# A change to a kernel

A Trainium2 kernel in raw Bass. Each change is traced through the code before it is run; then its result is given, and at the end why.

## The inputs

From the reference program:

~~~python
kernel_name = 'mk_xattn_ffn_d2_seqx_r4_1cfae7'
~~~

The reference program's inputs, by name, type and shape:

~~~text
x: float32 [4, 512, 512]
ctx_1024: float32 [4, 512, 256]
L0_xattn_Wq: float32 [128, 256]
L0_xattn_bq: float32 [128]
L0_xattn_Wk: float32 [128, 256]
L0_xattn_bk: float32 [128]
L0_ffn_w_router: float32 [512]
L0_ffn_wq: float32 [512, 2048]
L0_ffn_bq: float32 [2048]
L0_ffn_wk: float32 [512, 1024]
L0_ffn_bk: float32 [1024]
L0_ffn_wv: float32 [512, 1024]
L0_ffn_bv: float32 [1024]
L0_ffn_wo: float32 [2048, 512]
L0_ffn_w_gate: float32 [512, 2048]
L0_ffn_w_up: float32 [512, 2048]
L0_ffn_w_down: float32 [2048, 512]
L0_ffn_ln1_w: float32 [512]
L0_ffn_ln2_w: float32 [512]
L1_xattn_Wq: float32 [512, 512]
L1_xattn_bq: float32 [512]
L1_xattn_Wk: float32 [256, 512]
L1_xattn_bk: float32 [512]
L1_xattn_Wv: float32 [256, 512]
L1_xattn_bv: float32 [512]
L1_xattn_Wkv_dca: float32 [256, 1024]
L1_xattn_bkv_dca: float32 [1024]
L1_xattn_qn_w: float32 [32]
L1_xattn_qn_b: float32 [32]
L1_xattn_kn_w: float32 [32]
L1_xattn_kn_b: float32 [32]
L1_xattn_kn_dca_w: float32 [32]
L1_xattn_kn_dca_b: float32 [32]
L1_xattn_Wo: float32 [512, 512]
L1_xattn_bo: float32 [512]
L1_ffn_gate_w: float32 [512, 32]
L1_ffn_w_gate: float32 [32, 512, 352]
L1_ffn_w_up: float32 [32, 512, 352]
L1_ffn_w_down: float32 [32, 352, 512]
L1_ffn_sw_gate: float32 [512, 704]
L1_ffn_sw_up: float32 [512, 704]
L1_ffn_sw_down: float32 [704, 512]
~~~

## The kernel

This version passes the check below. Parts that the changes do not touch are left out, as marked.

~~~python
import math
from contextlib import ExitStack
import numpy as np
import concourse.bass as bass
from concourse import mybir
F32 = mybir.dt.float32
F32R = mybir.dt.float32r
I32 = mybir.dt.int32
U32 = mybir.dt.uint32
ALU = mybir.AluOpType
ACT = mybir.ActivationFunctionType
AX = mybir.AxisListType
P = 128
B, S, D = 4, 512, 512
TOK = B * S
NT = TOK // P
JT = S // P
CC = D // P
CTX = 256
KC = CTX // P
class Core:
# ... lines 22 to 27 stand in the diff
    return made
def end_stage(nc, c):
    with nc.Block() as block:
        @block.gpsimd
        def _(pool):
            nc.clear_and_free_semaphores(c.of_stage)
    c.of_stage = []
class Chain:
    def __init__(self, eng, sem, base=0):
        self.eng, self.sem, self.n, self.base = eng, sem, 0, base
# ... lines 38 to 44 left out
def load_constants(nc, c):
    with ExitStack() as stack:
        ctx_rows = sbuf(nc, stack, "ctx_rows", [P, 2, JT, CTX])
        const_loaded, ctx_even, ctx_odd, turned, copied = sems(
            nc, c, "c_", "const_loaded ctx_even ctx_odd turned copied")
        ctx_loaded = [ctx_even, ctx_odd]
        block = stack.enter_context(nc.Block())
# ... lines 52 to 72 left out
        def _(act):
            for b in range(B):
                act.wait_ge(turned, b + 1)
                for k in range(KC):
                    last = nc.scalar.copy(c.ctxT[:, b, k, :], c.bank[2 * (b % 2) + k][:])
                last.then_inc(copied, 1)
def map_attention(nc, c):
    with ExitStack() as stack:
# ... lines 81 to 94 left out
        w_loaded, w_turned, w_copied = sems(nc, c, "a_", "w_loaded w_turned w_copied")
        x_loaded = sems(nc, c, "a_", " ".join(f"x_loaded{b}" for b in range(B)))
        var_ready, rstd_ready, xln_ready, xln_turned, xlnT_ready = sems(
            nc, c, "a_", "var_ready rstd_ready xln_ready xln_turned xlnT_ready")
        qk_ready, qkT_ready, energy_ready, max_ready, exp_ready, prob_ready = sems(
            nc, c, "a_", "qk_ready qkT_ready energy_ready max_ready exp_ready prob_ready")
        prob_turned, attT_ready, mixed, added, dve_chain = sems(
            nc, c, "a_", "prob_turned attT_ready mixed added dve_chain")
        block = stack.enter_context(nc.Block())
# ... lines 104 to 165 left out
        def _(act):
# ... lines 167 to 176 left out
            def copy_att(b):
                act.wait_ge(prob_turned, b + 1)
                for k in range(CC):
                    last = nc.scalar.copy(attT[:, b % 2, k, :], c.bank[ATT_T[k]][:])
                last.then_inc(attT_ready, 1)
            def copy_xln(b):
                act.wait_ge(xln_turned, b + 1)
                for k in range(CC):
                    last = nc.scalar.copy(xlnT[:, k, :], c.bank[XLN_T[k]][:])
                last.then_inc(xlnT_ready, 1)
            act.wait_ge(w_turned, 1)
            for s in range(2):
                last = nc.scalar.copy(wT[:, s], c.bank[s][:, 0:CTX].rearrange("p (k d) -> p k d", k=KC))
# ... lines 190 to 271 left out
        last = nc.vector.bn_aggr(mv[:, t, :], c.stats[:, t, :])
# ... lines 273 to 275 left out
def token_choice_ffn(nc, c):
    CAP = S // 8
    GROUPS = B * CAP // P
    DH = 128
    HALF = DH // 2
    KVH = 8
    QH = 2
    HEAD_COLS = (QH + 2) * DH
    SLOTS = GROUPS * P
    INNER = 2048
    with ExitStack() as kept:
        slot_hot_T = sbuf(nc, kept, "b_slot_hot_T", [P, NT, P])
        picked = sbuf(nc, kept, "b_picked", [P, GROUPS, D])
        x1 = sbuf(nc, kept, "b_x1", [P, GROUPS, D])
        angle = sbuf(nc, kept, "b_angle", [P, GROUPS, 3, HALF])
        gate = sbuf(nc, kept, "b_gate", [P, GROUPS])
        hT = sbuf(nc, kept, "b_hT", [P, CC, SLOTS])
        ln_w = sbuf(nc, kept, "b_ln_w", [P, 2, CC])
# ... lines 294 to 299 stand in the diff
            rstd = sbuf(nc, stack, "b_rstd", [P, NT])
            w_router = sbuf(nc, stack, "b_w_router", [P, D])
            score = sbuf(nc, stack, "b_score", [P, NT])
            shift = sbuf(nc, stack, "b_shift", [P, NT])
            of_batch = sbuf(nc, stack, "b_of_batch", [B, S])
            left = sbuf(nc, stack, "b_left", [B, S])
            best = sbuf(nc, stack, "b_best", [B, CAP // 8, 8])
            picks = sbuf(nc, stack, "b_picks", [B, S])
            ones = sbuf(nc, stack, "b_ones", [B, S])
# ... lines 309 to 314 left out
            router_loaded, loaded, var_ready, rstd_ready, shift_ready, row_ready, score_ready, scores_turned, ones_set = sems(
                nc, c, "b_", "router_loaded loaded var_ready rstd_ready shift_ready row_ready score_ready scores_turned ones_set")
            slots_found, slots_turned, hot_ready, gathered, hot_turned, chain_dve, gate_ready, gate_exp = sems(
                nc, c, "b_", "slots_found slots_turned hot_ready gathered hot_turned chain_dve gate_ready gate_exp")
            block = stack.enter_context(nc.Block())
            @block.sync
            def _(sp):
                sp.dma_start(w_router[:], c.dram["L0_ffn_w_router"].partition_broadcast(P)).then_inc(router_loaded, 16)
                for dst, src in ((slot_base[:], c.dram["i_slot_base"]), (iota[:], c.dram["i_count"]),
# ... lines 324 to 326 left out
                    sp.dma_start(dst, src, allow_slow_non_contiguous=True).then_inc(loaded, 16)
                for k in range(CC):
                    rows = slice(k * P, (k + 1) * P)
                    for src, at, cols in ((c.dram["L0_ffn_wq"], 0, QH * DH), (c.dram["L0_ffn_wk"], QH * DH, DH),
                                          (c.dram["L0_ffn_wv"], (QH + 1) * DH, DH)):
                        sp.dma_start(w_heads[:, k, :, at:at + cols],
                                     src[rows, :].rearrange("p (h n) -> p h n", n=cols)).then_inc(heads_loaded, 16)
# ... lines 334 to 339 left out
            def _(dve):
# ... lines 341 to 370 left out
                for g in range(GROUPS):
                    last = nc.vector.tensor_copy(gate[:, g:g + 1], c.bank[2 + g][:, DH:DH + 1])
                last.then_inc(gate_ready, 1)
                for g in range(GROUPS):
                    nc.vector.tensor_copy(picked[:, g, :], c.bank[g][:])
                    nc.vector.tensor_copy(x1[:, g, :], c.bank[g][:])
# ... lines 377 to 379 left out
                chain.link(nc.vector.tensor_scalar(gate[:], gate[:], 1.0, None, ALU.add))
                nc.vector.reciprocal(gate[:], gate[:])
            @block.scalar
            def _(act):
# ... lines 384 to 389 left out
                nc.scalar.activation(gate[:], gate[:], ACT.Exp, scale=-1.0).then_inc(gate_exp, 1)
                act.wait_ge(hot_turned, 1)
                for q in range(4):
                    nc.scalar.copy(slot_hot_T[:, 4 * q:4 * q + 4, :], c.bank[4 + q][:].rearrange("p (t s) -> p t s", t=4))
# ... lines 394 to 422 left out
        def rms_turned(stack, pre, row, sq, which):
            ms = sbuf(nc, stack, pre + "ms", [P, GROUPS])
            squared, ms_ready, r_ready, row_ready, turned, hT_ready, chained = sems(
                nc, c, pre, "squared ms_ready r_ready row_ready turned hT_ready chained")
            def on_act(act):
                for g in range(GROUPS):
                    nc.scalar.activation(sq[:, g, :], row[:, g, :], ACT.Square, accum_out=ms[:, g:g + 1]).then_inc(squared, 1)
                act.wait_ge(turned, 1)
                for k in range(CC):
                    last = nc.scalar.mul(hT[:, k, :], c.bank[k // 2][:, (k % 2) * SLOTS:(k % 2 + 1) * SLOTS], ln_w[:, which, k:k + 1])
                last.then_inc(hT_ready, 1)
            def on_dve(dve):
                dve.wait_ge(squared, GROUPS)
                nc.vector.tensor_scalar(ms[:], ms[:], 1.0 / D, 1e-6, ALU.mult, ALU.add).then_inc(ms_ready, 1)
                dve.wait_ge(r_ready, 1)
                for g in range(GROUPS):
                    last = nc.vector.tensor_scalar(sq[:, g, :], row[:, g, :], ms[:, g:g + 1], None, ALU.mult)
                last.then_inc(row_ready, 1)
            def on_pool(pool):
                pool.wait_ge(ms_ready, 1)
                nc.gpsimd.tensor_tensor(ms[:], ms[:], c.minus_half[:, 0:GROUPS], ALU.pow).then_inc(r_ready, 1)
            def on_pe(pe):
                pe.wait_ge(row_ready, 1)
                for k in range(CC):
                    for g in range(GROUPS):
                        last = nc.tensor.transpose(c.bank[k // 2][:, (k % 2) * SLOTS + g * P:(k % 2) * SLOTS + (g + 1) * P],
# ... lines 449 to 455 stand in the diff
            causal = sbuf(nc, stack, "b_causal", [P, GROUPS * SLOTS])
            qkv = sbuf(nc, stack, "b_qkv", [P, 2, GROUPS, HEAD_COLS])
            turn = sbuf(nc, stack, "b_turn", [P, GROUPS, QH + 1, DH])
            qk = sbuf(nc, stack, "b_qk", [P, GROUPS, QH + 1, DH])
            qT = sbuf(nc, stack, "b_qT", [P, QH, SLOTS])
            kT = sbuf(nc, stack, "b_kT", [P, SLOTS])
            prob = sbuf(nc, stack, "b_prob", [P, QH, GROUPS * SLOTS])
            probT = sbuf(nc, stack, "b_probT", [P, GROUPS, QH * SLOTS])
            oT = sbuf(nc, stack, "b_oT", [P, QH * SLOTS])
            nmax = sbuf(nc, stack, "b_nmax", [P, QH * GROUPS])
            rsum = sbuf(nc, stack, "b_rsum", [P, QH * GROUPS])
            wo_even, wo_odd, bias_loaded, projected, biased_ready, qk_ready, qk_turned, qkT_ready = sems(
                nc, c, "b_", "wo_even wo_odd bias_loaded projected biased_ready qk_ready qk_turned qkT_ready")
            scored, max_ready, exp_ready, prob_ready, prob_turned, probT_ready, valued, oT_ready, out_ready, added = sems(
                nc, c, "b_", "scored max_ready exp_ready prob_ready prob_turned probT_ready valued oT_ready out_ready added")
# ... lines 471 to 477 stand in the diff
                for src, at, cols in ((c.dram["L0_ffn_bq"], 0, QH * DH), (c.dram["L0_ffn_bk"], QH * DH, DH),
                                      (c.dram["L0_ffn_bv"], (QH + 1) * DH, DH)):
                    sp.dma_start(bias[:, :, at:at + cols],
                                 src.partition_broadcast(P).rearrange("p (h n) -> p h n", n=cols)).then_inc(bias_loaded, 16)
                sp.dma_start(causal[:], c.dram["i_causal"]).then_inc(bias_loaded, 16)
                for h in range(KVH):
                    if h >= 2:
# ... lines 485 to 490 stand in the diff
            @block.vector
            def _(dve):
                rms_dve(dve)
                dve.wait_ge(bias_loaded, 4 * 16)
                def rotate(h, par):
                    dve.wait_ge(projected, h + 1)
                    for g in range(GROUPS):
                        last = nc.vector.tensor_tensor(qkv[:, par, g, :].unsqueeze(1), c.bank[g][:].unsqueeze(1),
                                                       bias[:, bass.ds(h, 1), :], ALU.add)
                    last.then_inc(biased_ready, 1)
                    dve.wait_ge(biased_ready, h + 1)
                    rows = qkv[:, par, :, 0:(QH + 1) * DH]
                    cos = angle[:, :, 0:1, :].broadcast_to((P, GROUPS, 2 * (QH + 1), HALF))
                    nc.vector.tensor_tensor(qk[:].rearrange("p g h (a d) -> p g (h a) d", a=2),
                                            rows.rearrange("p g (n d) -> p g n d", d=HALF), cos, ALU.mult)
                    for half, which in ((0, 2), (1, 1)):
                        other = rows.rearrange("p g (h a d) -> p g h a d", a=2, d=HALF)[:, :, :, 1 - half, :]
# ... lines 508 to 512 left out
                def add_out(h):
                    dve.wait_ge(out_ready, h + 1)
                    for g in range(GROUPS):
                        last = nc.vector.tensor_tensor(x1[:, g, :], x1[:, g, :], c.bank[6 + g][:], ALU.add)
                    last.then_inc(added, 1)
                def a_head(h, par, first=False, last_head=False):
# ... lines 519 to 529 left out
                    nc.vector.tensor_tensor(flat, flat, rsum[:].unsqueeze(2).broadcast_to((P, QH * GROUPS, SLOTS)),
# ... lines 531 to 538 left out
                with dve.Fori(1, KVH // 2 - 1) as n:
# ... lines 540 to 545 left out
            def _(act):
                rms_act(act)
                with act.Fori(0, KVH) as h:
                    act.wait_ge(qk_turned, h + 1)
                    nc.scalar.copy(qT[:].rearrange("p q s -> p (q s)"), c.bank[2][:])
                    nc.scalar.copy(kT[:], c.bank[3][:, 0:SLOTS]).then_inc(qkT_ready, 1)
                    act.wait_ge(max_ready, h + 1)
                    for n in range(QH * GROUPS):
                        q, g = divmod(n, GROUPS)
                        part = prob[:, q, g * SLOTS:(g + 1) * SLOTS]
                        last = nc.scalar.activation(part, part, ACT.Exp, bias=nmax[:, n:n + 1], accum_out=rsum[:, n:n + 1])
                    last.then_inc(exp_ready, 1)
                    act.wait_ge(prob_turned, h + 1)
                    for n in range(GROUPS):
                        last = nc.scalar.copy(probT[:, n, :], c.bank[4 + n][:])
                    last.then_inc(probT_ready, 1)
                    act.wait_ge(valued, h + 1)
                    nc.scalar.copy(oT[:], c.bank[2][:]).then_inc(oT_ready, 1)
            @block.tensor
            def _(pe):
                rms_pe(pe)
                pe.wait_ge(heads_loaded, 3 * CC * 16)
                def project(h, first=False):
                    if not first:
                        pe.wait_ge(biased_ready, h)
                    for g in range(GROUPS):
                        for k in range(CC):
                            last = nc.tensor.matmul(c.bank[g][:], hT[:, k, g * P:(g + 1) * P], w_heads[:, k, bass.ds(h, 1), :],
                                                    start=(k == 0), stop=(k == CC - 1))
                    last.then_inc(projected, 1)
                def out(h, par, loads, first=False):
# ... lines 577 to 580 left out
                    for g in range(GROUPS):
                        for q in range(QH):
                            last = nc.tensor.matmul(c.bank[6 + g][:], oT[:, q * SLOTS + g * P:q * SLOTS + (g + 1) * P],
                                                    w_o[:, par, q, :], start=(q == 0), stop=(q == QH - 1))
                    last.then_inc(out_ready, 1)
                def a_head(h, par, loads=1, first=False, second=False, last_head=False):
# ... lines 587 to 589 left out
                    for g in range(GROUPS):
                        for q in range(QH):
                            nc.tensor.transpose(c.bank[2][:, q * SLOTS + g * P:q * SLOTS + (g + 1) * P], qk[:, g, q, :], c.ident[:])
# ... lines 593 to 595 left out
                    for q in range(QH):
                        for g in range(GROUPS):
                            last = nc.tensor.matmul(c.bank[4 + q][:, g * SLOTS:(g + 1) * SLOTS], qT[:, q, g * P:(g + 1) * P],
# ... lines 599 to 605 left out
                    for q in range(QH):
                        for g in range(GROUPS):
                            for n in range(GROUPS):
                                last = nc.tensor.transpose(c.bank[4 + n][:, q * SLOTS + g * P:q * SLOTS + (g + 1) * P],
                                                           prob[:, q, g * SLOTS + n * P:g * SLOTS + (n + 1) * P], c.ident[:])
                    last.then_inc(prob_turned, 1)
                    pe.wait_ge(probT_ready, h + 1)
                    for n in range(GROUPS):
                        last = nc.tensor.matmul(c.bank[2][:], qkv[:, par, n, (QH + 1) * DH:(QH + 2) * DH], probT[:, n, :],
                                                start=(n == 0), stop=(n == GROUPS - 1))
                    last.then_inc(valued, 1)
                project(0, first=True)
                a_head(0, 0, first=True)
                a_head(1, 1, second=True)
                with pe.Fori(1, KVH // 2 - 1) as n:
                    a_head(n * 2, 0, n)
                    a_head(n * 2 + 1, 1, n + 1)
                a_head(KVH - 2, 0, KVH // 2 - 1)
                a_head(KVH - 1, 1, KVH // 2, last_head=True)
# ... lines 625 to 665 stand in the diff
                chain.link(nc.vector.tensor_tensor(x1[:], x1[:], picked[:], ALU.subtract))
                for g in range(GROUPS):
                    last = nc.vector.tensor_scalar(x1[:, g, :], x1[:, g, :], gate[:, g:g + 1], None, ALU.mult)
                last.then_inc(diff_ready, 1)
                for t in range(NT):
                    dve.wait_ge(spread, t + 1)
                    nc.vector.tensor_tensor(c.X[:, t, :], c.X[:, t, :], c.bank[t % 8][:], ALU.add).then_inc(landed, 1)
                    if t > 0:
                        row_stats(nc, dve, c, t - 1, landed, t)
# ... lines 675 to 724 stand in the diff
                        pe.wait_ge(landed, t - 7)
                    nc.tensor.matmul(c.bank[t % 8][:], slot_hot_T[:, t, :], x1[:, t // (NT // GROUPS), :],
                                     start=True, stop=True).then_inc(spread, 1)
X_H = 16
X_HD = D // X_H
X_LAST = 16
def project_heads(nc, c):
    H, HD, LAST = X_H, X_HD, X_LAST
    MAIN = S - LAST
    SCALE = HD ** -0.5
    with ExitStack() as stack:
# ... lines 736 to 746 left out
        rows = sbuf(nc, stack, "x_rows", [P, JT, D])
# ... lines 748 to 756 left out
        q_loaded, loaded, kv_loaded, affine_loaded, var_ready, rstd_ready, rows_ready, rows_turned, rowsT_ready, ctx_ready = sems(
            nc, c, "x_", "q_loaded loaded kv_loaded affine_loaded var_ready rstd_ready rows_ready rows_turned rowsT_ready ctx_ready")
        q_weights_ready, kv_weights_ready, q_done, kv_done, q_copied, k_copied, hvar_ready, hrstd_ready, squared, dve_chain = sems(
            nc, c, "x_", "q_weights_ready kv_weights_ready q_done kv_done q_copied k_copied hvar_ready hrstd_ready squared dve_chain")
        q_scaled, k_scaled, zeroed, stored_even, stored_odd = sems(
            nc, c, "x_", "q_scaled k_scaled zeroed stored_even stored_odd")
        stored = [stored_even, stored_odd]
        block = stack.enter_context(nc.Block())
# ... lines 765 to 769 left out
        def _(sp):
            end = slice(P - LAST, P)
# ... lines 772 to 774 left out
            for dst, src in (
# ... lines 776 to 779 left out
                sp.dma_start(dst, src).then_inc(loaded, 16)
# ... lines 781 to 787 left out
            for n, at, rows_, name in ((0, 0, slice(0, P), "qn_w"), (0, 1, slice(0, P), "qn_b"),
                                       (1, 0, slice(0, P), "kn_w"), (1, 1, slice(0, P), "kn_b"),
                                       (2, 0, slice(0, P - LAST), "kn_w"), (2, 1, slice(0, P - LAST), "kn_b"),
                                       (2, 0, end, "kn_dca_w"), (2, 1, end, "kn_dca_b")):
                sp.dma_start(affine[rows_, n, at, :], c.dram["L1_xattn_" + name].partition_broadcast(
# ... lines 793 to 800 left out
        def _(pool):
# ... lines 802 to 805 left out
            with pool.Fori(0, B) as b:
# ... lines 807 to 811 left out
        def _(dve):
            chain = Chain(dve, dve_chain)
            norm_rows_into(nc, dve, chain, c, mv, rstd, var_ready, rstd_ready, 1e-5)
            def write_rows(b):
                for j in range(JT):
                    t = b * JT + j
                    last = nc.vector.tensor_scalar(rows[:, j, :], c.X[:, t, :], mv[:, t, 0:1], rstd[:, t:t + 1],
                                                   ALU.subtract, ALU.mult)
# ... lines 820 to 824 left out
            def finish(b, a, tile, scaled):
# ... lines 826 to 828 left out
                for at, op in enumerate((ALU.mult, ALU.add)):
                    if a == 0:
                        last = nc.vector.tensor_tensor(heads, heads, affine[:, 0, at, :].unsqueeze(1).broadcast_to((P, JT * H, HD)), op)
                    else:
                        most = tile[:, 0:JT - 1, :].rearrange("p j (h d) -> p (j h) d", d=HD)
                        nc.vector.tensor_tensor(most, most, affine[:, 1, at, :].unsqueeze(1).broadcast_to((P, (JT - 1) * H, HD)), op)
                        end = by_head(tile[:, JT - 1, :])
                        last = nc.vector.tensor_tensor(end, end, affine[:, 2, at, :].unsqueeze(1).broadcast_to((P, H, HD)), op)
                    if at == 0:
# ... lines 838 to 884 left out
        def _(act):
            for b in range(B):
# ... lines 887 to 890 left out
                nc.scalar.copy(ctx_last[:, :, P - LAST:P], c.ctxT[:, b, :, MAIN:S]).then_inc(ctx_ready, 1)
# ... lines 892 to 938 left out
E_ = 32
TOPK = 6
EG = 4
EPG = E_ // EG
M = 352
# ... lines 944 to 950 left out
def hold_routing(nc, c, stack):
# ... lines 952 to 957 left out
    c.w_gate = sbuf(nc, stack, "f_w_gate", [P, CC, E_])
    c.iota = sbuf(nc, stack, "f_iota", [P, E_])
    c.part = sbuf(nc, stack, "f_part", [P, 1])
# ... lines 961 to 963 left out
    at = 0
# ... lines 965 to 987 left out
class Choice:
# ... lines 989 to 993 left out
        self.hot, self.member, self.rows = c.hot[:, :, of, :], c.member[:, of, :], c.hs[:, of, :]
# ... lines 995 to 1010 left out
    def find_top(self):
        nc, link = self.nc, self.link
        kept = self.best.unsqueeze(3).broadcast_to((P, self.n, EG, EPG))
# ... lines 1014 to 1031 left out
    def mark_hot(self):
        shape = (P, self.n, E_)
# ... lines 1034 to 1041 left out
def context_attention(nc, c):
    H, HD, LAST = X_H, X_HD, X_LAST
# ... lines 1044 to 1046 left out
    GROUPS = B * GPB
    LAST_P = P - LAST
    PAIRS = 2 * JT
    KINDS = ("q", "k")
    with ExitStack() as stack:
# ... lines 1052 to 1066 left out
        high = [sbuf(nc, stack, f"y_{a}_high", [P, 3, S], F32R) for a in KINDS]
        low = [sbuf(nc, stack, f"y_{a}_low", [P, 3, S], F32R) for a in KINDS]
# ... lines 1069 to 1074 left out
        const_loaded, w_loaded, zeros_set, zeros_stored, sel_ready, blank_set = sems(
            nc, c, "y_", "const_loaded w_loaded zeros_set zeros_stored sel_ready blank_set")
        rows_even, rows_odd, v_even, v_odd = sems(nc, c, "y_", "rows_even rows_odd v_even v_odd")
        q_turned, k_turned, q_high, k_high, q_exact, k_exact, q_low, k_low = sems(
            nc, c, "y_", "q_turned k_turned q_high k_high q_exact k_exact q_low k_low")
        scored, max_ready, nmax_turned, nmaxT_ready, shifted, exp_ready, added_two, added_three = sems(
            nc, c, "y_", "scored max_ready nmax_turned nmaxT_ready shifted exp_ready added_two added_three")
        summed, sums_ready, inverted, scales_ready, main_valued, last_valued, main_scaled, last_scaled = sems(
            nc, c, "y_", "summed sums_ready inverted scales_ready main_valued last_valued main_scaled last_scaled")
        mixed, out_ready, added = sems(nc, c, "y_", "mixed out_ready added")
        stats_ready, var_ready, rstd_ready, rows_ready, rows_turned, rowsT_ready, gated, logitsT_ready, logits_turned, exped = sems(
            nc, c, "y_", "stats_ready var_ready rstd_ready rows_ready rows_turned rowsT_ready gated logitsT_ready logits_turned exped")
        choice_loaded, set_loaded, choice_chain, weighed = sems(nc, c, "y_", "choice_loaded set_loaded choice_chain weighed")
# ... lines 1088 to 1097 left out
        def _(sp):
# ... lines 1099 to 1101 left out
            def load_rows(g):
                for kind, name in enumerate(("d_xq", "d_xk")):
                    sp.dma_start(row[kind][:, g % 2], of_group(name, g)).then_inc(rows_loaded[g % 2], 16)
# ... lines 1105 to 1120 left out
            sp.dma_start(c.w_gate[:], c.dram["L1_ffn_gate_w"].rearrange("(k p) n -> p k n", p=P)).then_inc(choice_loaded, 16)
            for dst, src in ((c.iota[:], c.dram["i_iota"][:, 0:E_]), (c.part[:], c.dram["i_part"]),
                             (c.earlier[:], c.dram["i_earlier"]), (c.steps_of[:], c.dram["i_steps"])):
                sp.dma_start(dst, src).then_inc(choice_loaded, 16)
            sp.wait_ge(zeros_set, 1)
            for g in range(GROUPS):
                if g + 2 < GROUPS:
                    for kind in range(2):
                        sp.wait_ge(turned[kind], g + 1)
# ... lines 1130 to 1137 left out
            for kind in range(2):
                sp.wait_ge(turned[kind], GROUPS)
                sp.wait_ge(low_ready[kind], GROUPS)
# ... lines 1141 to 1149 left out
        def _(pool):
            nc.gpsimd.memset(v_last[:], 0.0).then_inc(blank_set, 1)
            nc.gpsimd.memset(zeros[:], 0.0).then_inc(zeros_set, 1)
            def low_part(g, kind):
                pool.wait_ge(exact_ready[kind], g + 1)
                pool.wait_ge(high_ready[kind], g + 1)
                if g >= 3:
                    pool.wait_ge(shifted, (g - 2) * JT)
                nc.gpsimd.tensor_tensor(low[kind][:, g % 3, :], exact[kind][:], high[kind][:, g % 3, :].bitcast(F32),
                                        ALU.subtract).then_inc(low_ready[kind], 1)
# ... lines 1160 to 1168 left out
            def mix(g):
                pool.wait_ge(main_scaled, g + 1)
                pool.wait_ge(last_scaled, g + 1)
                if g // GPB >= 2:
                    pool.wait_ge(out_ready, (g // GPB - 1) * JT)
# ... lines 1174 to 1198 left out
        def _(dve):
# ... lines 1200 to 1226 left out
            def add_out(t):
                dve.wait_ge(out_ready, t + 1)
# ... lines 1229 to 1239 left out
            def norm_row(t):
# ... lines 1241 to 1249 left out
                nc.vector.tensor_scalar(c.hs[:, t, 0:D], c.X[:, t, :], c.mv[:, t, 0:1], c.rstd[:, t:t + 1],
                                        ALU.subtract, ALU.mult).then_inc(rows_ready, 1)
# ... lines 1252 to 1302 left out
        def _(act):
            def split(g, kind):
                act.wait_ge(turned[kind], g + 1)
                if g >= 3:
                    act.wait_ge(shifted, (g - 2) * JT)
                nc.scalar.copy(high[kind][:, g % 3, :], FIRST).then_inc(high_ready[kind], 1)
                if g >= 1:
                    act.wait_ge(low_ready[kind], g)
                nc.scalar.copy(exact[kind][:], FIRST).then_inc(exact_ready[kind], 1)
            def copy_nmaxT(g):
                act.wait_ge(nmax_turned, g + 1)
                nc.scalar.copy(nmaxT[:], FIRST).then_inc(nmaxT_ready, 1)
# ... lines 1315 to 1334 left out
            def copy_rowsT(b):
# ... lines 1336 to 1338 left out
                if b >= 2:
                    act.wait_ge(gated, 1)
                for k in range(CC):
                    act.wait_ge(rows_turned, b * CC + k + 1)
                    nc.scalar.copy(rowsT[HELD[b]][k], c.bank[k]).then_inc(rowsT_ready, 1)
            def turn_of(n, of):
                act.wait_ge(gated, n + 1)
                nc.scalar.copy(c.logitsT[of, :], LOGITS_T[of, :]).then_inc(logitsT_ready, 1)
# ... lines 1347 to 1359 left out
        def _(pe):
            def turn_rows(g, kind):
# ... lines 1362 to 1364 left out
                last.then_inc(turned[kind], 1)
            def scores(g, n):
# ... lines 1367 to 1372 left out
                for h in (h0, h0 + 1):
                    at = slice(h * HD, (h + 1) * HD)
# ... lines 1375 to 1382 left out
            def shifted_scores(g, n):
# ... lines 1384 to 1390 left out
                for part in range(4):
                    for h in range(HPG):
                        at = slice(h * HD, (h + 1) * HD)
# ... lines 1394 to 1431 left out
            def project(t):
# ... lines 1433 to 1439 left out
                last.then_inc(out_ready, 1)
            pe.wait_ge(sel_ready, 1)
            for g in range(2):
                for kind in range(2):
                    if g > 0 or kind > 0:
                        pe.wait_ge(exact_ready[1 - kind], g + kind)
# ... lines 1446 to 1457 left out
            def gate(batches):
# ... lines 1459 to 1463 left out
                last.then_inc(gated, 1)
# ... lines 1465 to 1543 left out
def routed_ffn(nc, c):
    ME = 3
# ... lines 1546 to 1549 left out
    with ExitStack() as stack:
        hs, gu_in, d_in, iota, part, steps_of = c.hs, c.gu_in, c.d_in, c.iota, c.part, c.steps_of
# ... lines 1552 to 1559 left out
        picked = [sbuf(nc, stack, f"e_picked{n}", [P, TOPK]) for n in range(2)]
# ... lines 1561 to 1564 left out
        mid = [sbuf(nc, stack, f"e_mid{n}", [P, M]) for n in range(2)]
        midT_high = sbuf(nc, stack, "e_midT_high", [P, ME, P], F32R)
        midT_low = sbuf(nc, stack, "e_midT_low", [P, ME, P], F32R)
# ... lines 1568 to 1579 left out
        members_ready, counted, expert_ready, expert_turned, dve_chain, slots_ready, table_ready, ones_set, tri_loaded = sems(
            nc, c, "r_", "members_ready counted expert_ready expert_turned dve_chain slots_ready table_ready ones_set tri_loaded")
        weights_ready, counts_taken, choice_ready = sems(nc, c, "r_", "weights_ready counts_taken choice_ready")
        scattered = sems(nc, c, "e_", " ".join(f"scattered{n}" for n in range(SCATTERS)))
        gathered = sems(nc, c, "e_", " ".join(f"gathered{n}" for n in range(GATHERS)))
        row_even, row_odd, y_even, y_odd, weight_taken, x_stored, set_high = sems(
            nc, c, "e_", "row_even row_odd y_even y_odd weight_taken x_stored set_high")
        row_loaded, y_stored = [row_even, row_odd], [y_even, y_odd]
        gate_loaded, up_loaded, down_loaded, arrivals_seen, high_ready, gate_split, up_split, down_split = sems(
            nc, c, "e_", "gate_loaded up_loaded down_loaded arrivals_seen high_ready gate_split up_split down_split")
        row_turned, rowT_high_ready, rowT_low_ready, gate_done, up_done, silu_ready, mid_ready, mid_turned = sems(
            nc, c, "e_", "row_turned rowT_high_ready rowT_low_ready gate_done up_done silu_ready mid_ready mid_turned")
        midT_high_ready, midT_low_ready, down_done, y_copied = sems(
# ... lines 1593 to 1601 left out
        def _(sp):
            def load(n, gate, up, down):
                sp.wait_ge(gate_split, n)
                sp.dma_start(gu_in[:, :, 0:M], gate.rearrange("(k p) n -> p k n", p=P)).then_inc(gate_loaded, 16)
                sp.wait_ge(up_split, n)
                sp.dma_start(gu_in[:, :, M:2 * M], up.rearrange("(k p) n -> p k n", p=P)).then_inc(up_loaded, 16)
                sp.wait_ge(down_split, n)
                sp.dma_start(d_in[:, 0:2, :], down[0:2 * P, :].rearrange("(k p) n -> p k n", p=P)).then_inc(down_loaded, 16)
                sp.dma_start(d_in[0:LAST_M, 2, :], down[2 * P:M, :]).then_inc(down_loaded, 16)
# ... lines 1611 to 1631 left out
        def _(pool):
            def arrived(sem, n):
                pool.wait_ge(sem, n)
                pool.nop().then_inc(arrivals_seen, 1)
            def split_down(par, highs):
# ... lines 1637 to 1640 left out
                nc.gpsimd.tensor_tensor(d_low[0:LAST_M, par, 2, :], d_in[0:LAST_M, 2, :],
                                        d_high[0:LAST_M, par, 2, :].bitcast(F32), ALU.subtract).then_inc(down_split, 1)
            def split(n, par, place, done=None):
# ... lines 1644 to 1650 left out
                nc.gpsimd.tensor_tensor(gu_low[:, par, :, 0:M], gu_in[:, :, 0:M], gu_high[:, par, :, 0:M].bitcast(F32),
                                        ALU.subtract).then_inc(gate_split, 1)
                pool.wait_ge(high_ready, 3 * place + 1)
                nc.gpsimd.tensor_tensor(gu_low[:, par, :, M:2 * M], gu_in[:, :, M:2 * M],
                                        gu_high[:, par, :, M:2 * M].bitcast(F32), ALU.subtract).then_inc(up_split, 1)
# ... lines 1656 to 1663 left out
            nc.gpsimd.tensor_tensor(gu_low[:, 0, :, M:2 * M], gu_in[:, :, M:2 * M],
                                    gu_high[:, 0, :, M:2 * M].bitcast(F32), ALU.subtract).then_inc(up_split, 1)
# ... lines 1666 to 1692 left out
        def pieces(par):
# ... lines 1694 to 1698 left out
        def _(act):
# ... lines 1700 to 1702 left out
            def silus(i, par):
                act.wait_ge(gate_done, i + 1)
                nc.scalar.activation(silu[par][:], G[par][:, 0:M], ACT.Silu).then_inc(silu_ready, 1)
            def copy_rowT(i, par):
                act.wait_ge(row_turned, i + 1)
                nc.scalar.copy(rowT_high[par][:], XT.rearrange("p (k n) -> p k n", k=CC)).then_inc(rowT_high_ready, 1)
            def copy_midT(i):
                act.wait_ge(mid_turned, i + 1)
                nc.scalar.copy(midT_high[:, 0:2, :], HT[:, 0:2 * P].rearrange("p (k n) -> p k n", k=2))
                nc.scalar.copy(midT_high[0:LAST_M, 2, :], HT[0:LAST_M, 2 * P:3 * P]).then_inc(midT_high_ready, 1)
# ... lines 1713 to 1733 left out
            nc.scalar.copy(gu_high[:, 0, :, 0:M], gu_in[:, :, 0:M]).then_inc(set_high, 1)
# ... lines 1735 to 1751 left out
        def _(dve):
            chain = Chain(dve, dve_chain)
            link = chain.link
            def low_rowT(i, par):
                dve.wait_ge(rowT_high_ready, i + 1)
                nc.vector.tensor_tensor(rowT_low[par][:], XT.rearrange("p (k n) -> p k n", k=CC),
                                        rowT_high[par][:].bitcast(F32), ALU.subtract).then_inc(rowT_low_ready, 1)
# ... lines 1759 to 1762 left out
            def low_midT(i):
                dve.wait_ge(midT_high_ready, i + 1)
                nc.vector.tensor_tensor(midT_low[:, 0:2, :], HT[:, 0:2 * P].rearrange("p (k n) -> p k n", k=2),
                                        midT_high[:, 0:2, :].bitcast(F32), ALU.subtract)
                nc.vector.tensor_tensor(midT_low[0:LAST_M, 2, :], HT[0:LAST_M, 2 * P:3 * P],
                                        midT_high[0:LAST_M, 2, :].bitcast(F32), ALU.subtract).then_inc(midT_low_ready, 1)
            def multiply(i, par, taken=None):
                dve.wait_ge(silu_ready, i + 1)
                dve.wait_ge(up_done, i + 1)
                if taken is None:
                    nc.vector.tensor_tensor(mid[par][:], silu[par][:], U[par][:, 0:M], ALU.mult).then_inc(mid_ready, 1)
                else:
                    dve.wait_ge(weight_taken, taken)
                    nc.vector.scalar_tensor_tensor(mid[par][:], silu[par][:], row_weight[par][:], U[par][:, 0:M],
                                                   ALU.mult, ALU.mult).then_inc(mid_ready, 1)
# ... lines 1778 to 1816 left out
            def lay_out_tiles():
# ... lines 1818 to 1821 left out
                for h in range(2):
                    of = slice(h * E_ // 2, (h + 1) * E_ // 2)
                    shape = (P, E_ // 2, NT)
# ... lines 1825 to 1848 left out
            nc.vector.tensor_tensor(gu_low[:, 0, :, 0:M], gu_in[:, :, 0:M], gu_high[:, 0, :, 0:M].bitcast(F32),
                                    ALU.subtract).then_inc(gate_split, 1)
# ... lines 1851 to 1895 left out
            for i in (TILES - 1, TILES - 2):
                dve.wait_ge(y_stored[i % 2], 16 * ((i - SHARED_TILES) // 2 + 1))
                dve.nop().then_inc(y_copied, 1)
        @block.tensor
        def _(pe):
# ... lines 1901 to 1919 left out
            def turn_mid(i, par):
                pe.wait_ge(mid_ready, i + 1)
                for k in range(ME):
                    n = cuts[k + 1] - cuts[k]
                    last = nc.tensor.transpose(HT[0:n, k * P:(k + 1) * P], mid[par][:, cuts[k]:cuts[k + 1]], c.ident[:])
                last.then_inc(mid_turned, 1)
            def product(bank, par, buffer, at, low_parts=None):
                for k in range(CC):
                    for n, w in enumerate((gu_high, gu_low)):
                        nc.tensor.matmul(bank[:, 0:M].unsqueeze(1), rowT_high[par][:, k, :],
                                         w[:, bass.ds(buffer, 1), k, at:at + M], start=(k == 0 and n == 0), stop=False)
                if low_parts is not None:
                    pe.wait_ge(rowT_low_ready, low_parts)
                for k in range(CC):
                    last = nc.tensor.matmul(bank[:, 0:M].unsqueeze(1), rowT_low[par][:, k, :],
                                            gu_high[:, bass.ds(buffer, 1), k, at:at + M],
                                            start=False, stop=(k == CC - 1))
                return last
            def down(i, par, e, before=None):
                buffer = e % 2
                pe.wait_ge(midT_high_ready, i + 1)
                pe.wait_ge(down_split, e + 1)
                if before is not None:
                    pe.wait_ge(y_copied, before)
                for k in range(ME):
                    n = cuts[k + 1] - cuts[k]
                    for m, w in enumerate((d_high, d_low)):
                        nc.tensor.matmul(Y[par].unsqueeze(1), midT_high[0:n, k, :], w[0:n, bass.ds(buffer, 1), k, :],
                                         start=(k == 0 and m == 0), stop=False)
                pe.wait_ge(midT_low_ready, i + 1)
                for k in range(ME):
                    n = cuts[k + 1] - cuts[k]
                    last = nc.tensor.matmul(Y[par].unsqueeze(1), midT_low[0:n, k, :], d_high[0:n, bass.ds(buffer, 1), k, :],
                                            start=False, stop=(k == ME - 1))
                last.then_inc(down_done, 1)
            def set_of(i):
                return pe.value_load(tile_set[0:1, bass.ds(i - SHARED_TILES, 1)], min_val=2, max_val=E_ + 1)
            def tile(i, par, e, old, more=True, loads=None, used=None, before=None, also=None):
# ... lines 1958 to 1962 left out
                product(G[par], par, buffer, 0, i + 1).then_inc(gate_done, 1)
# ... lines 1964 to 1968 left out
                product(U[par], par, buffer, M).then_inc(up_done, 1)
# ... lines 1970 to 1998 left out
def build(nc, aps, out):
    c = Core()
    c.dram = aps
    c.out = out
    c.of_stage = []
    with ExitStack() as stack:
# ... lines 2005 to 2009 left out
        c.bank = [c.psum[:, n, :] for n in range(8)]
        half_set, = sems(nc, c, "g_", "half_set")
# ... lines 2012 to 2066 left out
~~~

## The check

Each version is built for the chip and then run in the instruction-level simulator with its race detector on. The run must end, and the outputs must be finite and agree with the reference within bounds. A version can fail by a data race, a semaphore race, a deadlock, NaN or inf, wrong values, a read of memory that it has not written, or a refusal by the build. The simulator fills memory that was never written with NaN and refuses most reads of bytes that still belong to an earlier tile. The race detector takes semaphore waits and drains, with what follows from them, as order. Queue order serves between TensorE's matmuls and transposes, except in the row-tile case below; on another engine it does not order a compute instruction's write after an earlier compute instruction's read, whatever the distance. It also counts as data races, when nothing orders them, two engines on one PSUM bank and 32-partition quadrant, reads included; two matmuls from different row tiles of one tiling mode into one bank and quadrant; and two Pool instructions in which different Q7 cores both read or both write the same 16 partitions, the cores being counted from each operand's start partition. A wait on an engine's compute instruction covers its earlier compute instructions. Most reads of SBUF or PSUM bytes last written under another tensor's name are refused, padding included.

## Change 1, to the kernel above

~~~diff
--- before.py
+++ after.py
@@ -22,6 +22,8 @@
     pass
 def sbuf(nc, stack, name, shape, dt=F32):
     return stack.enter_context(nc.sbuf_tensor(name, shape, dt))
+def far_sbuf(nc, stack, name, shape, dt=F32):
+    return stack.enter_context(nc.sbuf_tensor(name, shape, dt, side="right"))
 def sems(nc, c, prefix, names):
     made = [nc.alloc_semaphore(prefix + n) for n in names.split()]
     c.of_stage += made
@@ -294,6 +296,20 @@
         heads_held = kept.enter_context(ExitStack())
         w_heads = sbuf(nc, heads_held, "b_w_heads", [P, CC, KVH, HEAD_COLS])
         heads_loaded, = sems(nc, c, "b_", "heads_loaded")
+        PARTS = INNER // 512
+        PIECES = [("gate", 0), ("up", 0)]
+        for n in range(1, PARTS):
+            PIECES += [("gate", n), ("up", n), ("down", n - 1)]
+        PIECES += [("down", PARTS - 1)]
+        RAW, RING, EARLY = 4, 4, 2
+        raw = [far_sbuf(nc, kept, f"b_raw{n}", [P, 4, 512]) for n in range(EARLY)]
+        raw_loaded = sems(nc, c, "b_", " ".join(f"raw{n}_loaded" for n in range(RAW)))
+        def load_piece(sp, p):
+            kind, n = PIECES[p]
+            cols = slice(n * 512, (n + 1) * 512)
+            src = c.dram["L0_ffn_w_" + kind]
+            src = src[cols, :] if kind == "down" else src[:, cols]
+            sp.dma_start(raw[p % RAW][:], src.rearrange("(k p) n -> p k n", p=P)).then_inc(raw_loaded[p % RAW], 16)
         with ExitStack() as stack:
             hs = sbuf(nc, stack, "b_hs", [P, NT, D])
             mv = sbuf(nc, stack, "b_mv", [P, NT, 2])
@@ -449,7 +465,7 @@
                                                    sq[:, g, k * P:(k + 1) * P], c.ident[:])
                 last.then_inc(turned, 1)
                 pe.wait_ge(hT_ready, 1)
-            return on_act, on_dve, on_pool, on_pe
+            return on_act, on_dve, on_pool, on_pe, hT_ready
         with ExitStack() as stack:
             w_o = sbuf(nc, stack, "b_w_o", [P, 2, QH, D])
             bias = sbuf(nc, stack, "b_bias", [P, KVH, HEAD_COLS])
@@ -471,7 +487,7 @@
             wo_loaded = [wo_even, wo_odd]
             turn_ready, masked, inverted = sems(nc, c, "b_", "turn_ready masked inverted")
             block = stack.enter_context(nc.Block())
-            rms_act, rms_dve, rms_pool, rms_pe = rms_turned(stack, "b_r1_", picked, qkv[:, 0], 0)
+            rms_act, rms_dve, rms_pool, rms_pe, _ = rms_turned(stack, "b_r1_", picked, qkv[:, 0], 0)
             SCALE = DH ** -0.5
             @block.sync
             def _(sp):
@@ -485,6 +501,9 @@
                         sp.wait_ge(out_ready, h - 1)
                     sp.dma_start(w_o[:, h % 2], c.dram["L0_ffn_wo"][h * QH * DH:(h + 1) * QH * DH, :].rearrange(
                         "(q d) n -> d q n", d=DH)).then_inc(wo_loaded[h % 2], 16)
+                    if h == 2:
+                        for p in range(EARLY):
+                            load_piece(sp, p)
             @block.gpsimd
             def _(pool):
                 rms_pool(pool)
@@ -625,41 +644,66 @@
                 out(KVH - 1, 1, KVH // 2)
         heads_held.close()
         with ExitStack() as stack:
-            PARTS = INNER // 512
-            w_gate = sbuf(nc, stack, "b_w_gate", [P, CC, INNER])
-            w_up = sbuf(nc, stack, "b_w_up", [P, CC, INNER])
-            w_down = sbuf(nc, stack, "b_w_down", [P, INNER // P, D])
+            raw += [sbuf(nc, stack, f"b_raw{n}", [P, 4, 512]) for n in range(EARLY, RAW)]
+            high, low = [[sbuf(nc, stack, f"b_w_{part}{n}", [P, 4, 512], F32R) for n in range(RING)] for part in ("high", "low")]
             act_g = sbuf(nc, stack, "b_act_g", [P, GROUPS, 512])
             mid = sbuf(nc, stack, "b_mid", [P, GROUPS, 512])
-            midT = sbuf(nc, stack, "b_midT", [P, GROUPS, 512])
-            part_loaded = sems(nc, c, "b_", " ".join(f"part{n}_loaded" for n in range(PARTS)))
+            midT_high, midT_low = [sbuf(nc, stack, f"b_midT_{part}", [P, GROUPS, 512], F32R) for part in ("high", "low")]
+            hT_high, hT_low = [sbuf(nc, stack, f"b_hT_{part}", [P, CC, SLOTS], F32R) for part in ("high", "low")]
             gated, upped, silu_ready, mid_ready, mid_turned, midT_ready, out_ready = sems(
                 nc, c, "b_", "gated upped silu_ready mid_ready mid_turned midT_ready mlp_ready")
             chain_dve, diff_ready, spread, landed = sems(nc, c, "b_", "chain3 diff_ready spread landed")
+            piece_high, piece_low, piece_used, hT_high_ready, hT_low_ready, midT_low_ready = sems(
+                nc, c, "b_", "piece_high piece_low piece_used hT_high_ready hT_low_ready midT_low_ready")
             block = stack.enter_context(nc.Block())
-            rms_act, rms_dve, rms_pool, rms_pe = rms_turned(stack, "b_r2_", x1, mid, 1)
+            rms_act, rms_dve, rms_pool, rms_pe, hT_written = rms_turned(stack, "b_r2_", x1, mid, 1)
             @block.sync
             def _(sp):
-                for n in range(PARTS):
-                    cols = slice(n * 512, (n + 1) * 512)
-                    for dst, src in ((w_gate, c.dram["L0_ffn_w_gate"]), (w_up, c.dram["L0_ffn_w_up"])):
-                        sp.dma_start(dst[:, :, cols], src.rearrange("(k p) n -> p k n", p=P)[:, :, cols]).then_inc(part_loaded[n], 16)
-                    sp.dma_start(w_down[:, n * 4:(n + 1) * 4, :], c.dram["L0_ffn_w_down"].rearrange("(k p) n -> p k n", p=P)[
-                        :, n * 4:(n + 1) * 4, :]).then_inc(part_loaded[n], 16)
+                for p in range(EARLY, len(PIECES)):
+                    if p >= RAW:
+                        sp.wait_ge(piece_low, p - RAW + 1)
+                    load_piece(sp, p)
             @block.gpsimd
             def _(pool):
                 rms_pool(pool)
             @block.vector
             def _(dve):
-                rms_dve(dve)
-                with dve.Fori(0, PARTS) as n:
+                def low_of(*pieces):
+                    for p in pieces:
+                        dve.wait_ge(piece_high, p + 1)
+                        nc.vector.tensor_tensor(low[p % RING][:], raw[p % RAW][:], high[p % RING][:].bitcast(F32), ALU.subtract).then_inc(piece_low, 1)
+                def multiply(n):
                     dve.wait_ge(silu_ready, n + 1)
                     dve.wait_ge(upped, n + 1)
                     for g in range(GROUPS):
                         last = nc.vector.tensor_tensor(mid[:, g, :], act_g[:, g, :], c.bank[2 + g][:], ALU.mult)
                     last.then_inc(mid_ready, 1)
+                def low_midT(n):
+                    dve.wait_ge(midT_ready, n + 1)
+                    for g in range(GROUPS):
+                        last = nc.vector.tensor_tensor(midT_low[:, g, :], c.bank[4 + g][:], midT_high[:, g, :].bitcast(F32), ALU.subtract)
+                    last.then_inc(midT_low_ready, 1)
+                low_of(0, 1)
+                rms_dve(dve)
+                dve.wait_ge(hT_high_ready, 1)
+                nc.vector.tensor_tensor(hT_low[:], hT[:], hT_high[:].bitcast(F32), ALU.subtract).then_inc(hT_low_ready, 1)
+                low_of(2, 3)
+                multiply(0)
+                low_of(4)
+                low_midT(0)
+                low_of(5)
+                multiply(1)
+                low_of(6, 7)
+                low_midT(1)
+                low_of(8)
+                multiply(2)
+                low_of(9, 10)
+                low_midT(2)
+                low_of(11)
+                multiply(3)
+                low_midT(3)
                 chain = Chain(dve, chain_dve)
-                dve.wait_ge(out_ready, 1)
+                dve.wait_ge(out_ready, PARTS)
                 for g in range(GROUPS):
                     last = nc.vector.tensor_tensor(x1[:, g, :], x1[:, g, :], c.bank[6 + g][:], ALU.add)
                 chain.link(last)
@@ -675,50 +719,91 @@
                 row_stats(nc, dve, c, NT - 1, landed, NT)
             @block.scalar
             def _(act):
-                rms_act(act)
-                with act.Fori(0, PARTS) as n:
+                def high_of(*pieces):
+                    for p in pieces:
+                        act.wait_ge(raw_loaded[p % RAW], 16 * (p // RAW + 1))
+                        if p >= RING:
+                            act.wait_ge(piece_used, p - RING + 1)
+                        nc.scalar.copy(high[p % RING][:], raw[p % RAW][:]).then_inc(piece_high, 1)
+                def silus(n):
                     act.wait_ge(gated, n + 1)
                     for g in range(GROUPS):
                         last = nc.scalar.activation(act_g[:, g, :], c.bank[g][:], ACT.Silu)
                     last.then_inc(silu_ready, 1)
+                def copy_midT(n):
                     act.wait_ge(mid_turned, n + 1)
                     for g in range(GROUPS):
-                        last = nc.scalar.copy(midT[:, g, :], c.bank[4 + g][:])
+                        last = nc.scalar.copy(midT_high[:, g, :], c.bank[4 + g][:])
                     last.then_inc(midT_ready, 1)
+                high_of(0, 1)
+                rms_act(act)
+                act.wait_ge(hT_written, 1)
+                nc.scalar.copy(hT_high[:], hT[:]).then_inc(hT_high_ready, 1)
+                high_of(2, 3)
+                silus(0)
+                high_of(4)
+                copy_midT(0)
+                silus(1)
+                high_of(5, 6, 7)
+                copy_midT(1)
+                silus(2)
+                high_of(8, 9, 10)
+                copy_midT(2)
+                silus(3)
+                high_of(11)
+                copy_midT(3)
             @block.tensor
             def _(pe):
                 rms_pe(pe)
-                def product(at, w, n):
+                def product(at, p):
+                    pe.wait_ge(piece_low, p + 1)
                     for g in range(GROUPS):
+                        rows = slice(g * P, (g + 1) * P)
                         for k in range(CC):
-                            last = nc.tensor.matmul(c.bank[at + g][:], hT[:, k, g * P:(g + 1) * P],
-                                                    w[:, k, n * 512:(n + 1) * 512], start=(k == 0), stop=(k == CC - 1))
+                            for m, w in enumerate((high, low)):
+                                nc.tensor.matmul(c.bank[at + g][:], hT_high[:, k, rows], w[p % RING][:, k, :], start=(k == 0 and m == 0), stop=False)
+                    pe.wait_ge(hT_low_ready, 1)
+                    for g in range(GROUPS):
+                        rows = slice(g * P, (g + 1) * P)
+                        for k in range(CC):
+                            last = nc.tensor.matmul(c.bank[at + g][:], hT_low[:, k, rows], high[p % RING][:, k, :], start=False, stop=(k == CC - 1))
                     return last
                 def turn_mid(n):
                     pe.wait_ge(mid_ready, n + 1)
+                    if n >= 1:
+                        pe.wait_ge(midT_low_ready, n)
                     for g in range(GROUPS):
                         for k in range(4):
                             last = nc.tensor.transpose(c.bank[4 + g][:, k * P:(k + 1) * P], mid[:, g, k * P:(k + 1) * P], c.ident[:])
                     last.then_inc(mid_turned, 1)
-                def down(n):
+                def down(n, p):
                     pe.wait_ge(midT_ready, n + 1)
+                    pe.wait_ge(piece_low, p + 1)
                     for g in range(GROUPS):
                         for k in range(4):
-                            last = nc.tensor.matmul(c.bank[6 + g][:], midT[:, g, k * P:(k + 1) * P], w_down[:, n * 4 + k, :],
-                                                    start=(n == 0 and k == 0), stop=(n == PARTS - 1 and k == 3))
+                            for m, w in enumerate((high, low)):
+                                nc.tensor.matmul(c.bank[6 + g][:], midT_high[:, g, k * P:(k + 1) * P], w[p % RING][:, k, :],
+                                                 start=(n == 0 and k == 0 and m == 0), stop=False)
+                    pe.wait_ge(midT_low_ready, n + 1)
+                    for g in range(GROUPS):
+                        for k in range(4):
+                            last = nc.tensor.matmul(c.bank[6 + g][:], midT_low[:, g, k * P:(k + 1) * P], high[p % RING][:, k, :],
+                                                    start=False, stop=(n == PARTS - 1 and k == 3))
                     return last
-                for n in range(PARTS):
-                    pe.wait_ge(part_loaded[n], 3 * 16)
-                    if n >= 1:
-                        pe.wait_ge(silu_ready, n)
-                    product(0, w_gate, n).then_inc(gated, 1)
-                    if n >= 1:
-                        turn_mid(n - 1)
-                    product(2, w_up, n).then_inc(upped, 1)
-                    if n >= 1:
-                        down(n - 1)
-                turn_mid(PARTS - 1)
-                down(PARTS - 1).then_inc(out_ready, 1)
+                for p, (kind, n) in enumerate(PIECES):
+                    if kind == "gate":
+                        if n >= 1:
+                            pe.wait_ge(silu_ready, n)
+                        product(0, p).then_inc(gated, 1)
+                    elif kind == "up":
+                        if n >= 1:
+                            turn_mid(n - 1)
+                        product(2, p).then_inc(upped, 1)
+                    else:
+                        if n == PARTS - 1:
+                            turn_mid(n)
+                        down(n, p).then_inc(out_ready, 1)
+                    pe.nop().then_inc(piece_used, 1)
                 pe.wait_ge(diff_ready, 1)
                 for t in range(NT):
                     if t >= 8:
~~~

### Trace

1. The diff, in order.
- `far_sbuf` allocates with `side="right"`.
- After `heads_loaded`: a 12-entry `PIECES`, two right-side `raw` buffers in `kept`, four `raw_loaded` semaphores, and `load_piece`.
- `rms_turned` also returns `hT_ready`; the first call drops it.
- SP issues pieces 0 and 1 at `h == 2` of the attention block.
- The second FFN block: whole weights become a ring (`raw`, `high`, `low`, four slots each). `hT` and `midT` gain F32R high and low parts. There are six new semaphores.
- SP, DVE, ACT and PE are rewritten around the ring; `mlp_ready` now counts 4.

2. `PIECES` by index: 0 g0, 1 u0, 2 g1, 3 u1, 4 d0, 5 g2, 6 u2, 7 d1, 8 g3, 9 u3, 10 d2, 11 d3. Gate and up sources are [512, 512] column slices, and down is a [512, 512] row slice. `(k p) n` gives [128, 4, 512], which matches `raw`.

3. Could a raw slot be overwritten while still read? Piece 4 refills slot 0 after `sp.wait_ge(piece_low, 1)`. DVE posts that after reading `raw[0]`, having itself waited on ACT's `piece_high`. Piece 7 waits for 4, and piece 11 refills slot 3 after 8. ACT waits for 16 on the first use of a slot, 32 on the second and 48 on the third. Each refill is issued after the previous full count was consumed, so two DMAs never share a semaphore in flight. Pieces 0 and 1 land in buffers held by `kept`, which no later stage tensor replaces. Those slots are sound.

4. Is every F32R operand written, and legal? `high` comes from `nc.scalar.copy`, `low` from a DVE subtraction into F32R, and `hT_high`, `hT_low`, `midT_high` and `midT_low` likewise. Both operands of every new matmul are F32R. The subtractions read SBUF at partition 0, or one PSUM bank plus SBUF. `hT` is read by ACT after `act.wait_ge(hT_written, 1)` and by DVE after `hT_high_ready`. All bytes have a writer under their own name.

5. Does the cycle of waits close?
- First trips: ACT raises pieces 0 and 1, DVE lowers them, the norm runs, then pieces 2 and 3 follow. g0 and u0 run, and `multiply(0)` raises `mid_ready` to 1.
- ACT `high_of(4)` needs `piece_used` 1, which g0 gives. PE runs g1, then `turn_mid(0)`, then u1. ACT runs `copy_midT(0)`, then `silus(1)` on `gated` 2.
- Middle: `high_of(5, 6, 7)` needs `piece_used` 2, 3, 4. The fourth is u1, already reachable since it needs only `piece_low` 4 and `mid_ready` 1. DVE `low_of(5)` sits before `multiply(1)`, and ACT has raised piece 5 without needing `multiply(1)`. d0 needs `piece_low` 5 and `midT_low_ready` 1, which precede `low_of(5)`.
- u2 needs `midT_low_ready` 1 and `piece_low` 7. `high_of(8, 9, 10)` needs 5, 6, 7, the last being u2. g3 needs `silu_ready` 3 and `piece_low` 9.
- Last: `high_of(11)` needs 8, which is d1. d2 needs `midT_low_ready` 3, before `low_of(11)`. `turn_mid(3)` needs `mid_ready` 4 and `midT_low_ready` 3; d3 brings `mlp_ready` to 4. No cycle.

6. Are the reused activations ordered?
- `silus(1)` overwrites `act_g` after `copy_midT(0)`, whose `mid_turned` 1 follows `mid_ready` 1, so `multiply(0)` has read it.
- `multiply(1)` overwrites `mid` after `upped` 2, issued behind `turn_mid(0)`.
- `copy_midT(1)` overwrites `midT_high` after `mid_turned` 2, behind d0 in PE order; DVE's read closed with `midT_low_ready` 1.
- `low_midT(1)` follows `midT_ready` 2, hence d0.

7. PSUM: g0 and g1 use banks 0 and 1, rewritten only after `silu_ready`. u1 rewrites banks 2 and 3 after `turn_mid(0)` waited on `mid_ready`. Banks 4 and 5 are retransposed after `midT_low_ready`, DVE's last read. Banks 6 and 7 hold the down group alone: `start` is true once, at n 0, k 0, m 0, and `stop` at n 3, k 3. In `product`, each g has its own bank, so its single `start` clears no other group's bits. The final spread comes after `diff_ready`, with every bank's readers behind it.

8. Is `pe.nop().then_inc(piece_used, 1)` a valid release of `high`? On silicon the Trainium skill's PSUM page warns that an increment on a trailing nop may fire while the matmul is in flight. Which overwrites depend on it?
- Pieces 4, 5, 6 reuse slots of 0, 1, 2. ACT has `gated` 1 before piece 4 and `gated` 2 (piece 2) before pieces 5 and 6, so matmul completion covers them.
- Piece 7 reuses slot 3, read by u1. ACT holds only `gated` 2 and `mid_turned` 1, both earlier than u1. The nop is the only order.
- Pieces 8 and 9 are covered by `gated` 3 (g2). Piece 10 reuses slot 2 of u2, again by the nop alone. Piece 11 is covered by `gated` 4.
- `low` is covered through `upped` and `midT_ready`.
Under the check as stated, a wait on an engine's compute instruction covers its earlier compute instructions, and the nop stands on the PE queue behind those matmuls. That closes it for the check, less firmly than the rest.

9. Values: the kept terms are high·high, high·low and low·high; only low·low is dropped. Each `product` pass sums all four k for each term, as the routed FFN does.

10. Space. The new second-block set is 16 KiB of left raw, 64 of high and low, 8 of `act_g` and `mid`, 8 of `midT` parts and 8 of `hT` parts: 104 KiB, against 108 KiB replaced. The early raw adds 16 KiB to `kept`, also across the router stage. That stage holds `w_heads` at 64 KiB and `hs` at 32 KiB; some of its other allocations are left out, so its total cannot be formed. The right side keeps the early raw apart from what `heads_held.close()` frees.

11. Weighing: waits, banks and values close. The riskiest new access is ACT's write of `high[3]` for piece 7 against u1's matmuls, closed by `act.wait_ge(piece_used, p - RING + 1)` only if the nop covers them, as the check's rule says. The router stage's space is the second doubt. A pass is the likelier forecast, with a data race next.

Verdict before the run: it passes the check (chance of passing: 64 in 100).

### Result

The version read memory that it had not written, or went out of bounds.

~~~text
RuntimeError: Attempt to read data for sbuf tensor b_hT_high (id: 81) accessed memory that's potentially conflicting with
  - b_qkv (line 24, 
~~~

## Trying a fix

The message, cut after "line 24,", says that a read of `b_hT_high` met bytes still belonging to the attention block's `b_qkv`. Line 24 is the allocation in `sbuf`. ACT writes all of `hT_high` with one copy after `hT_written`, then posts `hT_high_ready`; DVE waits for that, PE does not. PE leaves `rms_pe` on `hT_ready` 1, posted before the copy. `product(0, 0)` adds only `piece_low` 1, which `low_of(0, 1)` posts before `rms_dve`. Its first matmuls can therefore read `hT_high` too early; `hT_low_ready` is awaited only after them. The new operand in `product` set this off. PE must wait for `hT_high_ready` once before any product. The matmuls on `midT_high`, `midT_low`, `high`, `low` and `hT_low` have their waits.

~~~diff
--- before.py
+++ after.py
@@ -756,4 +756,5 @@
             def _(pe):
                 rms_pe(pe)
+                pe.wait_ge(hT_high_ready, 1)
                 def product(at, p):
                     pe.wait_ge(piece_low, p + 1)
~~~

The wait orders every matmul on `hT_high` after ACT's full copy. It closes no cycle: the copy needs `hT_written`, which needs only the transposes that PE has already issued, and `high_of(0, 1)` comes earlier. No space or count changes. The remaining risk is a fault hidden behind this one, first the release of `high[3]` by the `piece_used` nop, then something in the left-out lines. The check's queue rule favours the nop, so a pass is likelier. Chance of passing: 84 in 100.

The patched version failed with a data race.

~~~text
RaceCondition: Single-core race (core 0)
WRITE(b_w_high3) without proper synchronization with prior op READ(b_w_high3) which is PE instruction #705, but this WRITE is only synchronized with PE instructions through #684.
Prior Instruction I-1969 :  PE Matmult out=[dt.float32@psum_set+1536:[[4096, 128], [1, 512]]] in=[dt.float32r@b_w_high3_set:[[2048, 128], [1, 512]], dt.float32r@b_hT_low_set+128:[[1024, 128], [1, 128]]] start_tensor_calc=False stop_tensor_calc=False tile_size=(128, 128) tile_position=(0, 0) 
Current Instruction I-1815 : ACT TensorCopy wait:S[b_piece_used]>=4 out=[dt.float32r@b_w_high3_set:[[2048, 128], [1, 2048]]] in=[dt.float32@b_raw3_set:[[2048, 128], [1, 2048]]]  update:S[b_piece_high]++1
~~~

### A second try, on top of the first

The first fault is gone; the race it hid shows, the one step 8 found for piece 7. ACT's copy into `high[3]` waits `S[b_piece_used]>=4`, yet is ordered only through PE #684. The prior read, #705, is u1's `hT_low` matmul at k 0, g 1: offset 128, `psum_set+1536` being bank 3. The fourth `pe.nop().then_inc(piece_used, 1)` does not wait for those matmuls, against step 8's conclusion; piece 10 on u2 has the same gap. The release must come from a product's last matmul. `gated`, `upped` and `mlp_ready` already do: piece p - RING, of kind and n, has ended at count n + 1. Waiting on these in `high_of` replaces all eight releases without stalling PE; the nop and its semaphore go.

~~~diff
--- before.py
+++ after.py
@@ -654,6 +654,6 @@
                 nc, c, "b_", "gated upped silu_ready mid_ready mid_turned midT_ready mlp_ready")
             chain_dve, diff_ready, spread, landed = sems(nc, c, "b_", "chain3 diff_ready spread landed")
-            piece_high, piece_low, piece_used, hT_high_ready, hT_low_ready, midT_low_ready = sems(
-                nc, c, "b_", "piece_high piece_low piece_used hT_high_ready hT_low_ready midT_low_ready")
+            piece_high, piece_low, hT_high_ready, hT_low_ready, midT_low_ready = sems(
+                nc, c, "b_", "piece_high piece_low hT_high_ready hT_low_ready midT_low_ready")
             block = stack.enter_context(nc.Block())
             rms_act, rms_dve, rms_pool, rms_pe, hT_written = rms_turned(stack, "b_r2_", x1, mid, 1)
@@ -724,5 +724,6 @@
                         act.wait_ge(raw_loaded[p % RAW], 16 * (p // RAW + 1))
                         if p >= RING:
-                            act.wait_ge(piece_used, p - RING + 1)
+                            kind, of = PIECES[p - RING]
+                            act.wait_ge({"gate": gated, "up": upped, "down": out_ready}[kind], of + 1)
                         nc.scalar.copy(high[p % RING][:], raw[p % RAW][:]).then_inc(piece_high, 1)
                 def silus(n):
@@ -805,5 +806,4 @@
                             turn_mid(n)
                         down(n, p).then_inc(out_ready, 1)
-                    pe.nop().then_inc(piece_used, 1)
                 pe.wait_ge(diff_ready, 1)
                 for t in range(NT):
~~~

Pieces 4 to 11 now wait for `gated` 1, `upped` 1, `gated` 2, `upped` 2, `mlp_ready` 1, `gated` 3, `upped` 3 and `mlp_ready` 2, the last matmul of each slot's former user. The same products are awaited as before, so no cycle is added. DVE's `low` writes inherit the order through `piece_high`. `mlp_ready` may run ahead of ACT's wait, but its increments follow in TensorE order. A later fault in unprinted lines is the main doubt. Chance of passing: 87 in 100.

The patched version passed the check.

The run confirms both orders: PE's wait on `hT_high_ready` and ACT's waits on `gated`, `upped` or `mlp_ready`. No message named piece 10: its gap under the nop is inferred from the code, and the passing run covers only its new wait. The patched version was not run on a chip. The patch cures both faults, adds no order beyond what the slots need and gives up no part of the change. "The release must come from a product's last matmul" is too strong: a nop placed after PE's own wait on that matmul's semaphore would be ordered too. The first patch's forecast, "The check's queue rule favours the nop", was contradicted by the second run.

## Why change 1 failed

Two rules decide.

Most reads of bytes last written under another tensor's name are refused; that is the check's rule. Before the change the second block's products read `hT` itself, and the `hT_ready` wait in `rms_pe` protected it. A chip would be harmed: the Trainium skill's architecture page says engines run in parallel and synchronize only through semaphores, so the matmuls could multiply stale bytes.

The second rule concerns release. "A wait on an engine's compute instruction covers its earlier compute instructions" did not carry over to the bare nop: the race detector did not count the nop's increment as completion of the matmuls in front of it. The Trainium skill's PSUM page gives the same rule for a chip: the sequencer waits only for prior instructions to be dispatched, while an increment attached to the matmul fires on its completion. A chip could thus overwrite a weight slot still being read. Before the change each part's weights had their own columns in `w_gate` and `w_up` and their own rows in `w_down`, so no slot was reused and none needed a release.

The trace in hindsight. Step 4 went wrong. It showed that `hT` is read by ACT "after `act.wait_ge(hT_written, 1)`" and by DVE "after `hT_high_ready`", then concluded "All bytes have a writer under their own name". PE, which reads the new `hT_high` in every `product`, was never checked for order. Searching the diff for waits on `hT_high_ready` would have shown one, on `dve`. Step 5 ran the first product as "g0 and u0 run" without listing what PE had waited for, and asked only whether waits could be met, never whether one was missing. Step 11 repeated the error with "waits, banks and values close".

Step 8 found that the nop alone orders pieces 7 and 10, and cited the warning against it, then closed the point on the check's cover rule. The run after the first patch refused exactly that for piece 7. Step 11 had named the right access as the riskiest and still leaned on the same reading. The patched version needs no such reading: ACT waits on `gated`, `upped` or `out_ready`, posted by the matmuls themselves.

To carry over. When a change splits an operand into a new derived tensor, list every engine that reads it and name the wait, on its writer or on something ordered after it, that stands before the first read; a wait for the source tensor, or one placed later in the same function, does not serve. Release a reused buffer by an increment that follows the completion of its last reader: on that reader, on a later engine instruction whose completion covers it, on a drain, or on a nop behind a wait for it. A bare nop behind the reader does not serve.
